# A change to a kernel

A Trainium2 kernel in raw Bass. Each change is traced through the code before it is run; then its result is given, and at the end why.

## The inputs

The reference program's inputs, by name, type and shape:

~~~text
x: float32 [4, 256, 128]
ctx_1024: float32 [4, 256, 128]
mask_BxS2_bf0: bool [4, 256]
L0_xattn_Wq: float32 [128, 128]
L0_xattn_bq: float32 [128]
L0_xattn_Wk: float32 [128, 128]
L0_xattn_bk: float32 [128]
L0_xattn_Wv: float32 [128, 128]
L0_xattn_bv: float32 [128]
L0_xattn_Wo: float32 [128, 128]
L0_xattn_bo: float32 [128]
L0_ffn_k0: bool [256, 512]
L0_ffn_k1: bool [512, 512]
L0_ffn_k2: bool [512, 128]
L0_ffn_s0: float32 []
L0_ffn_s1: float32 []
L0_ffn_s2: float32 []
~~~

## The kernel

This version passes the check below. Parts that the changes do not touch are left out, as marked.

~~~python
from contextlib import ExitStack
import concourse.bass as bass
from concourse import mybir
import numpy as np
ALU = mybir.AluOpType
ACT = mybir.ActivationFunctionType
AX = mybir.AxisListType
F32 = mybir.dt.float32
BF16 = mybir.dt.bfloat16
F16 = mybir.dt.float16
U8 = mybir.dt.uint8
P = 128
B, T, C = 4, 256, 128
H, HD = 16, 8
NB = T // P
FH = 512
KC = FH // P
EPS = 1e-5
PARTS = 3
SLOTS = 8
EXTRA = SLOTS - 1
MASKF = PARTS
SROWS = SLOTS * HD
PAIRS = H // 2
QPART, KPART = (0, 1, 2, 0, 1, 2, 0), (0, 0, 0, 1, 1, 1, 2)
G = 4
NG = B * H // G
GPB = H // G
VW = 32
LNS = 2.0 ** 11
S0S = 2.0 ** -4
S1S = 2.0 ** -9
OUTS = 16.0
RINGED = ("T", "Q", "K", "V", "M", "N1", "N1b", "N2", "N3", "N4", "Fa", "Fb", "Ga", "Gb", "O")
POST = (
    dict(N1=0, N1b=1, N2=3, N3=5, N3x=5, N4=9, Fa=12, Fb=13, Ga=18, Ga2=19, Gb=22, Gb2=24, O=26),
    dict(N1=0, N1b=1, N2=4, N3=5, N3x=5, N4=9, Fa=11, Fb=14, Ga=18, Ga2=19, Gb=21, Gb2=25, O=28),
    dict(N1=1, N1b=1, N2=3, N3=5, N3x=5, N4=9, Fa=12, Fb=12, Ga=18, Ga2=21, Gb=22, Gb2=23, O=28),
    dict(N1=0, N1b=0, N2=2, N3=4, N3x=4, N4=6, Fa=7, Fb=7, Ga=9, Ga2=10, Gb=10, Gb2=10, O=12),
)
LATER = {
    "act": dict(V=0, N4=1, Fa=1, Fb=1, Ga2=0, Gb2=0, X1=0, X3=0),
    "dve": dict(Q=0, K=1, V=2, N1=1, N1b=1, N3=1, N3x=3, N4=1, Fa=2, Fb=2, Ga2=1, Gb2=1, O=1),
    "pool": dict(N3=3),
}
MLAG = 2
PREP = (
    dict(L=-1, Lx=-1, K=-1, T=-1, Q=-1, V=-1, X0=-1, X1=-1, X2=-1, X3=-1, X4=-1, Y=-1),
    dict(L=-1, Lx=-1, T=0, Q=1, K=0, V=1, X0=1, X1=2, X2=4, X3=7, X4=7, Y=7),
    dict(L=0, Lx=3, T=5, Q=7, K=8, V=9, X0=10, X1=11, X2=12, X3=13, X4=13, Y=13),
    dict(L=7, Lx=9, T=11, Q=13, K=14, V=15, X0=16, X1=17, X2=18, X3=19, X4=20, Y=22),
)
WSTEPS = (5, 7, 9, 12, 13, 15, 17, 21, 23)
Z1 = 13
FIRST = 2
LOADS = ((2, 4), (0,), (0, 3, 7), (0, 4))
WARM = 10
WARM2 = 6
LAG0, GROW, LAG = 11, 8, 13
PVLAG = 2
NSEL = FIRST * PARTS * 2 + 2
S1N, S2N, MN, PN = 2, 2, 3, 8
def program(nc, d):
# ... lines 64 to 66 left out
    side = {}
    def at(step, *task):
        side.setdefault(step, []).append(task)
    for b in range(B):
        for kind, step in PREP[b].items():
# ... lines 72 to 84 left out
    steps = sorted(x for x in side if x >= 0)
    def tasks_at(engine, step):
        if step == -1:
            return side[-1]
        return [(kind, b) for s in range(step + 1) for kind, b in side.get(s, [])
                if s + LATER.get(engine, {}).get(kind, 0) == step]
    last_step = max(max(steps) + 3, exp_step[-1] + PVLAG + 2)
    order = [t for s in range(-1, last_step + 1) for t in side.get(s, []) if t[0] in RINGED]
    slot_of, before, last, used = {}, {}, {}, {}
    for n, t in enumerate(order):
        step = next(s for s in side if t in side[s])
        k = min(range(MN + (S1N if step > heads else 0)), key=lambda k: (last.get(k, -1), k))
        before[t] = order[last[k]] if k in last else "maxima" if k >= MN else None
        slot_of[t] = (k, used.get(k, 0))
        last[k], used[k] = n, used.get(k, 0) + 1
    with ExitStack() as ctx:
        def sb(name, shape, dt):
            return ctx.enter_context(nc.sbuf_tensor(name, shape, dt))
        def sem(name):
            return ctx.enter_context(nc.semaphore(name))
        s1 = [ctx.enter_context(nc.psum_tensor(f"s1_{i}", [P, 512], F32)) for i in range(S1N)]
        s2 = [ctx.enter_context(nc.psum_tensor(f"s2_{i}", [P, 512], F32)) for i in range(S2N)]
        pv = ctx.enter_context(nc.psum_tensor("pv", [P, 512], F32))
        misc = [ctx.enter_context(nc.psum_tensor(f"misc{i}", [P, 512], F32)) for i in range(MN)] + s1
        x_sb = sb("x_sb", [P, B, NB, C], F32)
# ... lines 110 to 118 left out
        sel = sb("sel", [FIRST * 2 * HD, NSEL, P], BF16)
        rot = sb("rot", [P, 4, T], F32)
        mask8 = sb("mask8", [B, T], U8)
        maskb = sb("maskb", [B, T], BF16)
# ... lines 123 to 135 left out
        mv1 = sb("mv1", [P, B * NB, 2], F32)
        ve1 = sb("ve1", [P, B * NB], F32)
        rs1 = sb("rs1", [P, B * NB], F32)
        xn = sb("xn", [P, B, NB, C], F32)
# ... lines 140 to 144 left out
        parts = sb("parts", [P, B, 2, PARTS, T], BF16)
        warm = sb("warm", [P, 512], BF16)
        ones = sb("ones", [1, T], BF16)
        qs = sb("qs", [P, B, PAIRS, T], BF16)
        ks = sb("ks", [P, B, PAIRS, T], BF16)
        va = sb("va", [P, B, NB, H, VW], F32)
        pt = sb("pt", [P, PN, NB, T], F32)
        mx = sb("mx", [P, NG, NB, G], F32)
        mr = sb("mr", [P, NG, 2, NB, G], F32)
        mh = sb("mh", [P, NG, NB, G, PARTS], BF16)
        mT = sb("mT", [2 * PARTS, NG, 2, T], BF16)
        attU = sb("attU", [P, 2, GPB, T], F32)
        rden = sb("rden", [P, B, NB, H], F32)
        att = sb("att", [P, B, NB, C], F32)
        attT = sb("attT", [P, B, T], F32)
        x1 = sb("x1", [P, B, NB, C], F32)
        st2 = sb("st2", [P, B * NB, 6], F32)
        mv2 = sb("mv2", [P, B * NB, 2], F32)
        ve2 = sb("ve2", [P, B * NB], F32)
        rs2 = sb("rs2", [P, B * NB], F32)
        ln2 = sb("ln2", [P, B, NB, C], F32)
# ... lines 166 to 175 left out
        sel_in = sem("sel_in")
        small_in, identb_in, wq_in, wk_in, wvo_in, rotq_in, rotk_in = (
            sem(n) for n in ("small_in", "identb_in", "wq_in", "wk_in", "wvo_in", "rotq_in", "rotk_in"))
        mask_in, maskT_in, k0_in, k1_in, k2_in = (sem(n) for n in ("mask_in", "maskT_in", "k0_in", "k1_in", "k2_in"))
        extra_out, mask_out = sem("extra_out"), sem("mask_out")
        parts_out = [sem(f"parts_out{b}") for b in range(B)]
        stack_in = [[sem(f"stack_in{b}_{c}") for c in range(len(LOADS[b]))] for b in range(B)]
        shift_in = [sem(f"shift_in{g}") for g in range(NG)]
        out_done = sem("out_done")
        misc_full = [sem(f"misc_full{i}") for i in range(MN + S1N)]
        names = ("half_set", "va_set", "keep_done", "warm_set", "maskb_done",
                 "stats1", "aggr1", "var1", "rstd1", "xn_done", "xb_done",
                 "ones_set", "stack_full", "first_k", "first_q", "xT_done", "rcq_done", "rck_done", "va_done",
                 "w0_step", "w0_done", "w1_done", "w2_done", "alpha_step",
                 "s1_full", "max_done", "m_step", "mparts_done", "mT_done", "s2_full", "exp_done",
                 "pv_full", "attU_done", "rden_done", "att_done", "attT_done", "x1_done", "stats2", "aggr2",
                 "var2", "rstd2", "ln2_done", "lnh_done", "lnl_done", "r1h_done", "r1l_done", "r2h_done",
                 "r2l_done", "o_done")
        S = {n: sem(n) for n in names}
        split_q0, split_k0 = sem("split_q0"), sem("split_k0")
        split_done = [(split_q0, split_k0)] + [(x, x) for x in (sem(f"split{b}") for b in range(1, B))]
        sm = lambda n: S[n]
        block = ctx.enter_context(nc.Block())
        @block.sync
        def _(sp):
            sp.dma_start(x_sb[:, 0], d["x"][:, 0]).then_inc(x_first, 16)
            sp.dma_start(wk, d["wqk"][:, 2 * C:4 * C]).then_inc(wk_in, 16)
            sp.dma_start(rot[:, 2:4], d["rot"][:, 2:4]).then_inc(rotk_in, 16)
            sp.dma_start(wq, d["wqk"][:, 0:2 * C]).then_inc(wq_in, 16)
            sp.dma_start(rot[:, 0:2], d["rot"][:, 0:2]).then_inc(rotq_in, 16)
            sp.dma_start(mask8[:], d["mask"]).then_inc(mask_in, 16)
            sp.dma_start(sel[:], d["sel"]).then_inc(sel_in, 16)
            sp.dma_start(wvo[:], d["wvo"]).then_inc(wvo_in, 16)
            sp.dma_start(x_sb[:, 1:], d["x"][:, 1:]).then_inc(x_rest, 16)
            sp.dma_start(cT[:, 1:], d["ctx"][:, 1:]).then_inc(c_rest, 16)
            sp.dma_start(d["scr"][:, :, :, EXTRA].rearrange("b i p t -> b (i p) t"),
                         d["extra"].unsqueeze(0).to_broadcast([B, 2 * P, T])).then_inc(extra_out, 16)
            sp.dma_start(identb[:], d["identb"]).then_inc(identb_in, 16)
            sp.dma_start(k0[:], d["k0"].rearrange("(i p) f -> p i f", p=P)).then_inc(k0_in, 16)
            sp.dma_start(maskT[:], d["maskT"]).then_inc(maskT_in, 16)
            sp.wait_ge(sm("maskb_done"), 1)
            sp.wait_ge(extra_out, 16)
            sp.dma_start(d["scr"][:, 1, :, EXTRA].rearrange("b (h e) t -> e b h t", e=HD)[MASKF],
                         maskb[:].unsqueeze(1).to_broadcast([B, H, T])).then_inc(mask_out, 16)
            def split_part(i, b, part):
                sp.wait_ge(split_done[b][i], (2, 4, 5)[part])
            def store_parts(b):
                q, k = d["scr"][b, 0], d["scr"][b, 1]
                split_part(1, b, 0)
                sp.dma_start(k[:, 0:3], parts[:, b, 1, 0:1].to_broadcast([P, 3, T])).then_inc(parts_out[b], 16)
                split_part(0, b, 0)
                sp.dma_start(q[:, 6:7], parts[:, b, 0, 0:1]).then_inc(parts_out[b], 16)
                split_part(1, b, 1)
                sp.dma_start(k[:, 3:6], parts[:, b, 1, 1:2].to_broadcast([P, 3, T])).then_inc(parts_out[b], 16)
                split_part(1, b, 2)
                sp.dma_start(k[:, 6:7], parts[:, b, 1, 2:3]).then_inc(parts_out[b], 16)
                split_part(0, b, 2)
                sp.dma_start(q[:, 0:6].rearrange("p (m s) t -> p m (s t)", m=2),
                             parts[:, b, 0].rearrange("p s t -> p (s t)").unsqueeze(1).to_broadcast([P, 2, 3 * T]))\
                    .then_inc(parts_out[b], 16)
            def load_stacks(b, c):
                q, k = d["scr"][b, 0], d["scr"][b, 1]
                js = slice(LOADS[b][c], (LOADS[b] + (PAIRS,))[c + 1])
                if b == 0 and c == 0:
                    sp.wait_ge(mask_out, 16)
                sp.wait_ge(parts_out[b], 5 * 16)
                sp.dma_start(ks[:, b, js], k.rearrange("(j e) s t -> (e s) j t", e=2 * HD)[:, js]).then_inc(stack_in[b][c], 16)
                sp.dma_start(qs[:, b, js], q.rearrange("(j e) s t -> (e s) j t", e=2 * HD)[:, js]).then_inc(stack_in[b][c], 16)
            def shift(g):
                b, h0 = divmod(G * g, H)
                sp.wait_ge(sm("mT_done"), g + 1)
                for par in range(2):
                    r = SROWS * par + EXTRA
                    sp.dma_start(qs[r:r + SLOTS * (PARTS - 1) + 1:SLOTS, b, h0 // 2:(h0 + G) // 2],
                                 mT[PARTS * par:PARTS * (par + 1), g]).then_inc(shift_in[g], 16)
            def store(b):
                sp.wait_ge(sm("o_done"), b + 1)
                sp.dma_start(d["out"][:, b], o_sb[:, b]).then_inc(out_done, 16)
            for s in range(-1, last_step + 1):
# ... lines 255 to 259 left out
                for kind, b in side.get(s, []):
# ... lines 261 to 264 left out
                    if kind == "Z" and b == (0, len(LOADS[0]) - 1):
                        sp.dma_start(k1[:], d["k1"].rearrange("(k p) f -> p k f", p=P)).then_inc(k1_in, 16)
                        sp.dma_start(k2[:], d["k2"].rearrange("(k p) f -> p k f", p=P)).then_inc(k2_in, 16)
            sp.wait_ge(out_done, 16 * B)
        def split(eng, b, i, step):
            done = split_done[b][i % 2]
            of = slice(0, 2) if i == 2 else slice(i, i + 1)
            r, rest = rq[:, b, of], rr[:, b, of]
            part = [parts[:, b, of, k] for k in range(PARTS)]
            copy = eng.copy if eng is nc.scalar else eng.tensor_copy if eng is nc.vector else None
            if step == 0:
                if i != 1:
                    eng.wait_ge(sm("rcq_done"), 2 * b + 2)
                if i != 0:
                    eng.wait_ge(sm("rck_done"), 2 * b + 2)
                ins = eng.tensor_tensor(r, rca[:, b, of], rcb[:, b, of], ALU.add)
            else:
                eng.wait_ge(done, step)
                if step == 1:
                    ins = copy(part[0], r)
                if step == 2:
                    ins = eng.tensor_tensor(rest, r, part[0], ALU.subtract)
                if step == 3:
                    ins = copy(part[1], rest)
                if step == 4:
                    ins = eng.tensor_tensor(part[2], rest, part[1], ALU.subtract)
            ins.then_inc(done, 1)
        @block.tensor
        def _(pe):
            def bank(task):
                k, _ = slot_of[task]
                return misc[k], misc_full[k]
            def claim(task):
                k, _ = slot_of[task]
                if before[task] == "maxima":
                    pe.wait_ge(sm("max_done"), heads)
                elif before[task]:
                    kind, b = before[task]
                    reader, count = {
                        "T": ("xT_done", b + 1), "Q": ("rcq_done", 2 * b + 2), "K": ("rck_done", 2 * b + 2),
                        "V": ("va_done", b + 1), "M": ("mT_done", b + 1),
                        "N1": ("att_done", NB * b + 1), "N1b": ("att_done", NB * b + 2),
                        "N2": ("attT_done", b + 1), "N3": ("x1_done", b + 1), "N4": ("lnl_done", b + 1),
                        "Fa": ("r1l_done", 2 * b + 1), "Fb": ("r1l_done", 2 * b + 2),
                        "Ga": ("r2l_done", 2 * b + 1), "Gb": ("r2l_done", 2 * b + 2), "O": ("o_done", b + 1),
                    }[kind]
                    pe.wait_ge(sm(reader), count)
                return misc[k], misc_full[k]
            def T_(b):
                pe.wait_ge(sm("xn_done"), b + 1)
                if b == 0:
                    pe.wait_ge(small_in, 16)
                ps, full = claim(("T", b))
                for n in range(NB):
                    mm = pe.transpose(ps[:, n * P:(n + 1) * P], xn[:, b, n], ident[:])
                mm.then_inc(full, 1)
            def QK_(b, kind):
                if kind == "Q":
                    pe.wait_ge(sm("xT_done"), b + 1)
                else:
                    pe.wait_ge(c_in[b], 16)
                if b == 0:
                    pe.wait_ge(wq_in if kind == "Q" else wk_in, 16)
                ps, full = claim((kind, b))
                w, of = (wq, xT) if kind == "Q" else (wk, cT)
                for r in range(2):
                    mm = pe.matmul(ps[:, r * T:(r + 1) * T], w[:, r * C:(r + 1) * C], of[:, b], start=True, stop=True)
                mm.then_inc(full, 1)
            def V_(b):
                if b == 0:
                    pe.wait_ge(wvo_in, 16)
                pe.wait_ge(c_in[b], 16)
                ps, full = claim(("V", b))
                for n in range(NB):
                    mm = pe.matmul(ps[:, n * C:(n + 1) * C], cT[:, b, n * P:(n + 1) * P], wv[:], start=True, stop=True)
                mm.then_inc(full, 1)
            def M_(g):
                pe.wait_ge(sm("mparts_done"), g + 1)
                ps, full = claim(("M", g))
                out = ps[:].bitcast(BF16)
                if g == 0:
                    pe.wait_ge(identb_in, 16)
                for m in range(2):
                    for n in range(NB):
                        at_ = (m * NB + n) * P
                        mm = pe.transpose(out[0:2 * PARTS, at_:at_ + P],
                                          mh[:, g, n, 2 * m:2 * m + 2].rearrange("p g k -> p (g k)"), identb[:])
                mm.then_inc(full, 1)
            def first_stack(j):
                rows = slice(0, FIRST * 2 * HD)
                def select(ps, i, at_):
                    for k in range(PARTS):
                        if j == 0:
                            pe.wait_ge((split_q0, split_k0)[i], (2, 4, 5)[k])
                        pe.matmul(ps, sel[:, at_ + k], parts[rows, 0, i, k], start=(k == 0), stop=False)
                if j == 0:
                    pe.wait_ge(sel_in, 16)
                kps = (s1[0], s2[0])[j][:, 0:T]
                select(kps, 1, PARTS * j)
                if j == 0:
                    pe.wait_ge(sm("maskb_done"), 1)
                    pe.wait_ge(sm("ones_set"), 1)
                pe.matmul(kps, sel[0:B, NSEL - 2], maskb[:], start=False, stop=False)
                pe.matmul(kps, sel[0:1, NSEL - 1], ones[:], start=False, stop=True).then_inc(sm("stack_full"), 1)
                qps = (s2[1], pv)[j][:, 0:T]
                select(qps, 0, PARTS * (FIRST + j))
                pe.matmul(qps, sel[0:1, NSEL - 2], ones[:], start=False, stop=True).then_inc(sm("stack_full"), 1)
            def rows(h):
                r = SROWS * (h % 2)
                return slice(r, r + SROWS)
            def score_max(i, n):
                b, h = divmod(i, H)
                if n == 0:
                    if i < 2 * FIRST and i % 2 == 0:
                        pe.wait_ge(sm("first_k"), i // 2 + 1)
                        pe.wait_ge(sm("first_q"), i // 2 + 1)
                    if h % 2 == 0 and h // 2 in LOADS[b]:
                        pe.wait_ge(stack_in[b][LOADS[b].index(h // 2)], 2 * 16)
# ... lines 383 to 386 left out
                if n == NB - 1:
                    mm.then_inc(sm("s1_full"), 1)
            def score_exp(i, n):
                b, h = divmod(i, H)
                if n == 0:
                    if i % G == 0:
                        pe.wait_ge(shift_in[i // G], 2 * 16)
                    if i >= S2N:
                        pe.wait_ge(sm("exp_done"), i - S2N + 1)
                mm = pe.matmul(s2[i % S2N][:, n * T:(n + 1) * T], ks[rows(h), b, h // 2, n * P:(n + 1) * P],
                               qs[rows(h), b, h // 2], start=True, stop=True)
                if n == NB - 1:
                    mm.then_inc(sm("s2_full"), 1)
            def values(g, n):
                b, h0 = divmod(G * g, H)
                if n == 0:
                    pe.wait_ge(sm("exp_done"), G * (g + 1))
                    pe.wait_ge(sm("va_done"), b + 1)
                    if g == 0:
                        pe.wait_ge(sm("va_set"), 1)
                        pe.wait_ge(sm("keep_done"), 1)
                    if g >= 1:
# ... lines 409 to 412 left out
                if n == NB - 1:
                    mm.then_inc(sm("pv_full"), 1)
            def N1_(b, n):
                pe.wait_ge(sm("attU_done"), GPB * (b + 1))
                ps, full = claim(("N1" if n == 0 else "N1b", b))
                for q in range(GPB):
                    mm = pe.transpose(ps[:, q * P:(q + 1) * P], attU[:, b % 2, q, n * P:(n + 1) * P], ident[:])
                mm.then_inc(full, 1)
            def N2_(b):
                ps, full = claim(("N2", b))
                for n in range(NB):
                    pe.wait_ge(sm("att_done"), NB * b + n + 1)
                    mm = pe.transpose(ps[:, n * P:(n + 1) * P], att[:, b, n], ident[:])
                mm.then_inc(full, 1)
            def N3_(b):
                pe.wait_ge(sm("attT_done"), b + 1)
                ps, full = claim(("N3", b))
                for n in range(NB):
                    mm = pe.matmul(ps[:, n * C:(n + 1) * C], attT[:, b, n * P:(n + 1) * P], wo[:], start=True, stop=True)
                mm.then_inc(full, 1)
            def N4_(b):
                ps, full = claim(("N4", b))
                for n in range(NB):
                    pe.wait_ge(sm("ln2_done"), NB * b + n + 1)
                    mm = pe.transpose(ps[:, n * P:(n + 1) * P], ln2[:, b, n], ident[:])
                mm.then_inc(full, 1)
            def F_(b, f):
                if b == 0 and f == 0:
                    pe.wait_ge(sm("w0_done"), 1)
                ps, full = claim(("Fa" if f == 0 else "Fb", b))
                for o in range(2):
                    w = w0[:, (2 * f + o) * P:(2 * f + o + 1) * P]
                    for part, done in ((lnh, "lnh_done"), (lnl, "lnl_done")):
                        pe.wait_ge(sm(done), b + 1)
                        mm = pe.matmul(ps[:, o * T:(o + 1) * T], w, part[:, b % 2], start=part is lnh, stop=part is lnl)
                mm.then_inc(full, 1)
            def G_(b, f, o):
                kind = ("Ga", "Gb")[f]
# ... lines 451 to 459 left out
                if o == 1:
                    mm.then_inc(full, 1)
            def O_(b):
                if b == 0:
                    pe.wait_ge(sm("w2_done"), 1)
                ps, full = claim(("O", b))
                for n in range(NB):
                    for part, done in ((r2h, "r2h_done"), (r2l, "r2l_done")):
                        for k in range(KC):
                            pe.wait_ge(sm(done), 2 * b + k // 2 + 1)
                            mm = pe.matmul(ps[:, n * C:(n + 1) * C], part[:, b % 2, k, n * P:(n + 1) * P], w2[:, k],
                                           start=(part is r2h and k == 0), stop=(part is r2l and k == KC - 1))
                mm.then_inc(full, 1)
            tasks = {"T": T_, "Q": lambda b: QK_(b, "Q"), "K": lambda b: QK_(b, "K"), "V": V_, "M": M_,
                     "N1": lambda b: N1_(b, 0), "N1b": lambda b: N1_(b, 1), "N2": N2_, "N3": N3_, "N4": N4_,
# ... lines 475 to 478 left out
                pe.matmul(s1[0][:], warm[:, 0:P], warm[:], start=True, stop=True)
            for kind, b in tasks_at("pe", -1):
                if kind in tasks:
                    tasks[kind](b)
            for _ in range(WARM2):
                pe.matmul(s1[0][:], warm[:, 0:P], warm[:], start=True, stop=True)
            for j in range(FIRST):
                first_stack(j)
            for s in range(last_step + 1):
                for n in range(NB):
                    if s < heads:
                        score_max(s, n)
                    if s in exp_at:
                        score_exp(exp_at[s], n)
# ... lines 493 to 500 left out
        def _(v):
            def open_(task):
                k, use = slot_of[task]
                v.wait_ge(misc_full[k], use + 1)
                return misc[k]
            def norm1(b):
                v.wait_ge(x_in[b], 16)
                for n in range(NB):
                    v.bn_stats(st1[:, b * NB + n], x_sb[:, b, n]).then_inc(sm("stats1"), 1)
                v.wait_ge(sm("stats1"), NB * (b + 1))
                for n in range(NB):
                    v.bn_aggr(mv1[:, b * NB + n], st1[:, b * NB + n]).then_inc(sm("aggr1"), 1)
            def norm1b(b):
                v.wait_ge(sm("rstd1"), b + 1)
                for n in range(NB):
                    i = b * NB + n
                    ins = v.tensor_scalar(xn[:, b, n], x_sb[:, b, n], mv1[:, i, 0:1], rs1[:, i:i + 1], ALU.subtract, ALU.mult)
                ins.then_inc(sm("xn_done"), 1)
            def rope(b, kind):
                i = 0 if kind == "Q" else 1
                if b == 0:
                    v.wait_ge((rotq_in, rotk_in)[i], 16)
                    v.wait_ge(small_in, 16)
                ps = open_((kind, b))
                done = sm("rcq_done" if kind == "Q" else "rck_done")
                v.scalar_tensor_tensor(rca[:, b, i], ps[:, 0:T], qkbias[:, 2 * i:2 * i + 1], rot[:, 2 * i], ALU.add, ALU.mult)\
                    .then_inc(done, 1)
                v.scalar_tensor_tensor(rcb[:, b, i], ps[:, T:2 * T], qkbias[:, 2 * i + 1:2 * i + 2], rot[:, 2 * i + 1],
                                       ALU.add, ALU.mult).then_inc(done, 1)
            def maximum(i):
                g, j = divmod(i, G)
                v.wait_ge(sm("s1_full"), i + 1)
                v.tensor_reduce(mx[:, g, :, j], s1[i % S1N][:].rearrange("p (n t) -> p n t", n=NB), AX.X, ALU.max)\
                    .then_inc(sm("max_done"), 1)
            def N1_(b, n):
                ps = open_(("N1" if n == 0 else "N1b", b))
                heads_ = ps[:].rearrange("p (h w) -> p h w", w=VW)
                v.reciprocal(rden[:, b, n], heads_[:, :, HD]).then_inc(sm("rden_done"), 1)
                v.wait_ge(sm("rden_done"), NB * b + n + 1)
                v.tensor_tensor(att[:, b, n].rearrange("p (h e) -> p h e", h=H), heads_[:, :, 0:HD],
                                rden[:, b, n].unsqueeze(2).to_broadcast([P, H, HD]), ALU.mult).then_inc(sm("att_done"), 1)
            def N3_(b):
                ps = open_(("N3", b))
                v.wait_ge(sm("xb_done"), b + 1)
                v.tensor_tensor(x1[:, b].rearrange("p n c -> p (n c)"), ps[:, 0:NB * C], xb[:, b].rearrange("p n c -> p (n c)"),
                                ALU.add).then_inc(sm("x1_done"), 1)
                v.wait_ge(sm("x1_done"), b + 1)
                for n in range(NB):
                    v.bn_stats(st2[:, b * NB + n], x1[:, b, n]).then_inc(sm("stats2"), 1)
                v.wait_ge(sm("stats2"), NB * (b + 1))
                for n in range(NB):
                    v.bn_aggr(mv2[:, b * NB + n], st2[:, b * NB + n]).then_inc(sm("aggr2"), 1)
            def N3b_(b):
                v.wait_ge(sm("rstd2"), b + 1)
                for n in range(NB):
                    i = b * NB + n
                    v.tensor_scalar(ln2[:, b, n], x1[:, b, n], mv2[:, i, 0:1], rs2[:, i:i + 1], ALU.subtract, ALU.mult)\
                        .then_inc(sm("ln2_done"), 1)
            def N4_(b):
                ps = open_(("N4", b))
                v.wait_ge(sm("lnh_done"), b + 1)
                v.scalar_tensor_tensor(lnl[:, b % 2], ps[:, 0:T], LNS, lnh[:, b % 2], ALU.mult, ALU.subtract).then_inc(sm("lnl_done"), 1)
            def relu_lo(b, f, kinds, hi, lo, hi_done, lo_done):
                ps = open_((kinds[f], b))
                v.wait_ge(sm(hi_done), 2 * b + f + 1)
                v.scalar_tensor_tensor(lo[:, b % 2, 2 * f:2 * f + 2].rearrange("p k t -> p (k t)"), ps[:], 0.0,
                                       hi[:, b % 2, 2 * f:2 * f + 2].rearrange("p k t -> p (k t)"), ALU.max, ALU.subtract)\
                    .then_inc(sm(lo_done), 1)
            def O_(b):
                ps = open_(("O", b))
                if b == 0:
                    v.wait_ge(sm("alpha_step"), 3)
                v.scalar_tensor_tensor(o_sb[:, b].rearrange("p n c -> p (n c)"), ps[:, 0:NB * C], alpha[:, 2:3],
                                       x1[:, b].rearrange("p n c -> p (n c)"), ALU.mult, ALU.add).then_inc(sm("o_done"), 1)
            def first_k(j):
                v.wait_ge(sm("stack_full"), 2 * j + 1)
                v.tensor_copy(ks[:, 0, j], (s1[0], s2[0])[j][:, 0:T]).then_inc(sm("first_k"), 1)
            tasks = {"L": norm1, "Lx": norm1b, "Q": lambda b: rope(b, "Q"), "K": lambda b: rope(b, "K"),
                     "N1": lambda b: N1_(b, 0), "N1b": lambda b: N1_(b, 1), "N3": N3_, "N3x": N3b_, "N4": N4_,
                     "Fa": lambda b: relu_lo(b, 0, ("Fa", "Fb"), r1h, r1l, "r1h_done", "r1l_done"),
                     "Fb": lambda b: relu_lo(b, 1, ("Fa", "Fb"), r1h, r1l, "r1h_done", "r1l_done"),
                     "Ga2": lambda b: relu_lo(b, 0, ("Ga", "Gb"), r2h, r2l, "r2h_done", "r2l_done"),
                     "Gb2": lambda b: relu_lo(b, 1, ("Ga", "Gb"), r2h, r2l, "r2h_done", "r2l_done"), "O": O_}
            norm1(0)
            norm1b(0)
            rope(0, "K")
            for step in range(3):
                split(nc.vector, 0, 1, step)
            rope(0, "Q")
            for step in range(3, 5):
                split(nc.vector, 0, 1, step)
            v.wait_ge(mask_in, 16)
            v.tensor_scalar(maskb[:], mask8[:], -3.0e38, None, ALU.mult).then_inc(sm("maskb_done"), 1)
            norm1(1)
            norm1b(1)
            first_k(0)
            first_k(1)
            for s in range(last_step + 1):
                if s < heads:
                    maximum(s)
                for kind, b in tasks_at("dve", s):
                    if kind in tasks:
                        tasks[kind](b)
        @block.scalar
        def _(a):
            a.dma_start(cT[:, 0], d["ctx"][:, 0]).then_inc(c_first, 16)
            a.dma_start(small[:], d["small"]).then_inc(small_in, 16)
            def open_(task):
                k, use = slot_of[task]
                a.wait_ge(misc_full[k], use + 1)
                return misc[k]
            def T_(b):
                ps = open_(("T", b))
                a.copy(xT[:, b], ps[:, 0:T]).then_inc(sm("xT_done"), 1)
            def V_(b):
                ps = open_(("V", b))
                a.copy(va[:, b, :, :, 0:HD].rearrange("p n h e -> p (n h) e"),
                       ps[:, 0:NB * C].rearrange("p (h e) -> p h e", e=HD)).then_inc(sm("va_done"), 1)
            def M_(g):
                ps = open_(("M", g))
                a.copy(mT[:, g].rearrange("p m t -> p (m t)"), ps[:].bitcast(BF16)[0:2 * PARTS, 0:2 * T]).then_inc(sm("mT_done"), 1)
            def exponential(i):
                a.wait_ge(sm("s2_full"), i + 1)
                if i >= PN:
                    a.wait_ge(sm("pv_full"), (i - PN) // G + 1)
                a.activation(pt[:, i % PN].rearrange("p n t -> p (n t)"), s2[i % S2N][:], ACT.Exp).then_inc(sm("exp_done"), 1)
            def attU_copy(g):
                b = g // GPB
                if b >= 2 and g % GPB == 0:
                    a.wait_ge(sm("att_done"), NB * (b - 1))
                a.wait_ge(sm("pv_full"), g + 1)
                a.copy(attU[:, b % 2, g % GPB], pv[:, 0:T]).then_inc(sm("attU_done"), 1)
            def N2_(b):
                ps = open_(("N2", b))
                a.activation(attT[:, b], ps[:, 0:T], ACT.Identity, bias=bv, scale=1.0).then_inc(sm("attT_done"), 1)
            def N4_(b):
                ps = open_(("N4", b))
                if b >= 2:
                    a.wait_ge(sm("r1h_done"), 2 * (b - 1))
                a.activation(lnh[:, b % 2], ps[:, 0:T], ACT.Copy, scale=LNS).then_inc(sm("lnh_done"), 1)
            def relu_hi(b, f, kinds, hi, hi_done):
                ps = open_((kinds[f], b))
                a.activation(hi[:, b % 2, 2 * f:2 * f + 2].rearrange("p k t -> p (k t)"), ps[:], ACT.Relu)\
                    .then_inc(sm(hi_done), 1)
            def w12(k):
                if k == 0:
                    a.wait_ge(k1_in, 16)
                    a.wait_ge(sm("w0_step"), 5)
                if k < KC:
                    a.activation(w1[:, k], k1[:, k], ACT.Identity, bias=sgn[:, 7:8], scale=sgn[:, 6:7]).then_inc(sm("w1_done"), 1)
                else:
                    a.wait_ge(k2_in, 16)
                    a.wait_ge(sm("half_set"), 2)
                    a.activation(w2[:].rearrange("p k c -> p (k c)"), k2[:].rearrange("p k c -> p (k c)"), ACT.Identity,
                                 bias=minus1[:], scale=2.0).then_inc(sm("w2_done"), 1)
            tasks = {"V": V_, "w1": w12, "w2": w12, "X1": lambda b: split(nc.scalar, b, 2, 1), "X3": lambda b: split(nc.scalar, b, 2, 3), "T": T_, "M": M_, "N2": N2_, "N4": N4_,
                     "Fa": lambda b: relu_hi(b, 0, ("Fa", "Fb"), r1h, "r1h_done"),
                     "Fb": lambda b: relu_hi(b, 1, ("Fa", "Fb"), r1h, "r1h_done"),
                     "Ga2": lambda b: relu_hi(b, 0, ("Ga", "Gb"), r2h, "r2h_done"),
                     "Gb2": lambda b: relu_hi(b, 1, ("Ga", "Gb"), r2h, "r2h_done")}
            def first_q(j):
                a.wait_ge(sm("stack_full"), 2 * j + 2)
                a.copy(qs[:, 0, j], (s2[1], pv)[j][:, 0:T]).then_inc(sm("first_q"), 1)
            T_(0)
            split(nc.scalar, 0, 0, 1)
            split(nc.scalar, 0, 0, 3)
            V_(0)
            for j in range(FIRST):
                first_q(j)
            for s in range(last_step + 1):
                if s in exp_at:
                    exponential(exp_at[s])
                e = exp_at.get(s - PVLAG - 1, 0)
# ... lines 674 to 678 left out
        @block.gpsimd
        def _(p):
            p.memset(warm[:], 0.0).then_inc(sm("warm_set"), 1)
            p.memset(ones[:], 1.0).then_inc(sm("ones_set"), 1)
            p.memset(half[:], -0.5).then_inc(sm("half_set"), 1)
            p.memset(minus1[:], -1.0).then_inc(sm("half_set"), 1)
            def rstd(b, mv, ve, out, aggr, var):
                cols = slice(NB * b, NB * (b + 1))
                p.wait_ge(sm(aggr), NB * (b + 1))
                p.tensor_scalar(ve[:, cols], mv[:, cols, 1], EPS, None, ALU.add).then_inc(sm(var), 1)
                p.wait_ge(sm(var), b + 1)
                return p.tensor_tensor(out, ve[:, cols], half[:, cols], ALU.pow)
            p.wait_ge(sm("half_set"), 1)
            def norm1(b):
                rstd(b, mv1, ve1, rs1[:, NB * b:NB * (b + 1)], "aggr1", "var1").then_inc(sm("rstd1"), 1)
            norm1(0)
            split(nc.gpsimd, 0, 0, 0)
            split(nc.gpsimd, 0, 0, 2)
            split(nc.gpsimd, 0, 0, 4)
            norm1(1)
            p.memset(va[:, :, :, :, HD + 1:VW], 0.0).then_inc(sm("va_set"), 1)
            p.wait_ge(small_in, 16)
            n = 0
            def step(ins):
                nonlocal n
                n += 1
                ins.then_inc(sm("w0_step"), 1)
                p.wait_ge(sm("w0_step"), n)
            step(p.tensor_scalar(sgn[:, 0:2], sc[:, 0:2], 0.0, 2.0, ALU.is_ge, ALU.mult))
# ... lines 708 to 710 left out
            step(p.tensor_scalar(sgn[:, 7:8], sgn[:, 3:4], -S1S, None, ALU.mult))
            p.tensor_tensor(alpha[:, 0:1], sgn[:, 4:5], sgn[:, 5:6], ALU.mult).then_inc(sm("alpha_step"), 1)
            p.wait_ge(sm("alpha_step"), 1)
            p.tensor_tensor(alpha[:, 1:2], alpha[:, 0:1], sc[:, 2:3], ALU.mult).then_inc(sm("alpha_step"), 1)
            p.wait_ge(sm("alpha_step"), 2)
            p.tensor_scalar(alpha[:, 2:3], alpha[:, 1:2], OUTS, None, ALU.mult).then_inc(sm("alpha_step"), 1)
            p.wait_ge(k0_in, 16)
            step(p.tensor_scalar(w0d[:], k0[:], sgn[:, 2:3], 2 * S0S, ALU.mult, ALU.mult))
            p.tensor_tensor(w0[:], w0d[:, 0], w0d[:, 1], ALU.subtract).then_inc(sm("w0_done"), 1)
            def xb_(b):
                p.wait_ge(x_in[b], 16)
                for n_ in range(NB):
                    ins = p.tensor_tensor(xb[:, b, n_], x_sb[:, b, n_], bob[:], ALU.add)
                ins.then_inc(sm("xb_done"), 1)
            def shift_parts(g):
                p.wait_ge(sm("max_done"), G * (g + 1))
                out = [mh[:, g, :, :, k] for k in range(PARTS)]
                p.tensor_scalar(out[0], mx[:, g], -1.0, None, ALU.mult).then_inc(sm("m_step"), 1)
                p.wait_ge(sm("m_step"), 4 * g + 1)
                p.tensor_tensor(mr[:, g, 0], mx[:, g], out[0], ALU.add).then_inc(sm("m_step"), 1)
                p.wait_ge(sm("m_step"), 4 * g + 2)
                p.tensor_scalar(out[1], mr[:, g, 0], -1.0, None, ALU.mult).then_inc(sm("m_step"), 1)
                p.wait_ge(sm("m_step"), 4 * g + 3)
                p.tensor_tensor(mr[:, g, 1], mr[:, g, 0], out[1], ALU.add).then_inc(sm("m_step"), 1)
                p.wait_ge(sm("m_step"), 4 * g + 4)
                p.tensor_scalar(out[2], mr[:, g, 1], -1.0, None, ALU.mult).then_inc(sm("mparts_done"), 1)
            def keep_column():
                p.wait_ge(maskT_in, 16)
                p.tensor_scalar(va[:, :, :, :, HD].rearrange("p b n h -> p (b n) h"),
                                maskT[:].rearrange("p b n -> p (b n)").unsqueeze(2).to_broadcast([P, B * NB, H]),
                                -1.0, 1.0, ALU.mult, ALU.add).then_inc(sm("keep_done"), 1)
            def N3_(b):
                cols = slice(b * NB, (b + 1) * NB)
                rstd(b, mv2, ve2, rs2[:, cols], "aggr2", "var2").then_inc(sm("rstd2"), 1)
            for s in range(last_step + 1):
                if s % G == G - 1 and s < heads:
                    shift_parts(s // G)
                for kind, b in tasks_at("pool", s):
                    if kind in ("X0", "X2", "X4"):
                        split(nc.gpsimd, b, 2, int(kind[1]))
                    if kind == "L":
                        norm1(b)
                    if kind == "keep":
                        keep_column()
                    if kind == "xb":
                        xb_(b)
                    if kind == "N3":
                        N3_(b)
def rotation_tables():
# ... lines 760 to 767 left out
    rows = []
# ... lines 769 to 771 left out
    table = np.stack([np.tile(r, (H, 1)) for r in rows], axis=1)
    return np.ascontiguousarray(table.astype(f))
def selections():
    s = np.zeros((FIRST * 2, HD, NSEL, 2, HD, SLOTS), np.float32)
    for j in range(FIRST):
        for par in range(2):
            for e in range(HD):
                for slot in range(EXTRA):
                    s[2 * j + par, e, PARTS * j + KPART[slot], par, e, slot] = 1
                    s[2 * j + par, e, PARTS * (FIRST + j) + QPART[slot], par, e, slot] = 1
    s[0, 0, NSEL - 2, :, MASKF, EXTRA] = 1
    s[0, 0, NSEL - 1, :, :PARTS, EXTRA] = 1
    return s.reshape(FIRST * 2 * HD, NSEL, P)
def kernel(**inputs):
    import concourse.bacc as bacc
    import ml_dtypes
    from concourse.bass_utils import run_bass_kernel_spmd
    g = {k: np.asarray(v) for k, v in inputs.items()}
    swap = np.arange(C).reshape(-1, 2)[:, ::-1].reshape(-1)
    wq, wk, bq, bk = (g[f"L0_xattn_{n}"] for n in ("Wq", "Wk", "bq", "bk"))
    extra = np.zeros((2, H, HD, T), np.float32)
    extra[0, :, MASKF] = 1
    extra[1, :, :PARTS] = 1
    extra = extra.reshape(2 * P, T)
    arrays = {
        "x": g["x"].reshape(B, NB, P, C).transpose(2, 0, 1, 3), "ctx": g["ctx_1024"].transpose(2, 0, 1), "mask": g["mask_BxS2_bf0"],
        "maskT": g["mask_BxS2_bf0"].reshape(B, NB, P).transpose(2, 0, 1),
        "wqk": np.concatenate([wq, wq[:, swap], wk, wk[:, swap]], axis=1),
        "wvo": np.concatenate([g["L0_xattn_Wv"], g["L0_xattn_Wo"]], axis=1),
        "small": np.concatenate([
            np.eye(P, dtype=np.float32), np.broadcast_to(g["L0_xattn_bo"], (P, C)),
            np.stack([bq, bq[swap], bk, bk[swap], g["L0_xattn_bv"]], axis=1),
            np.broadcast_to(np.stack([g["L0_ffn_s0"], g["L0_ffn_s1"], g["L0_ffn_s2"]]), (P, 3))], axis=1),
        "k0": g["L0_ffn_k0"], "k1": g["L0_ffn_k1"], "k2": g["L0_ffn_k2"],
        "identb": np.eye(P).astype(ml_dtypes.bfloat16), "extra": extra.astype(ml_dtypes.bfloat16),
        "rot": rotation_tables(), "sel": selections().astype(ml_dtypes.bfloat16),
    }
    arrays = {k: np.ascontiguousarray(v) for k, v in arrays.items()}
    nc = bacc.Bacc("TRN2", target_bir_lowering=False, num_devices=1)
    d = {k: nc.dram_tensor(f"in_{k}", v.shape, mybir.dt.from_np(v.dtype), kind="ExternalInput").ap()
         for k, v in arrays.items()}
    d["scr"] = nc.dram_tensor("scr", (B, 2, P, SLOTS, T), BF16, kind="Internal").ap()
    d["out"] = nc.dram_tensor("out", (P, B, NB, C), F32, kind="ExternalOutput").ap()
    program(nc, d)
    r = run_bass_kernel_spmd(nc, [{f"in_{k}": v for k, v in arrays.items()}], core_ids=[0])
    return np.ascontiguousarray(r.results[0]["out"].transpose(1, 2, 0, 3)).reshape(B, T, C)
~~~

## The check

Each version is built for the chip and then run in the instruction-level simulator with its race detector on. The run must end, and the outputs must be finite and agree with the reference within bounds. A version can fail by a data race, a semaphore race, a deadlock, NaN or inf, wrong values, a read of memory that it has not written, or a refusal by the build. The simulator fills memory that was never written with NaN and refuses most reads of bytes that still belong to an earlier tile.

## Change 1, to the kernel above

~~~diff
--- before.py
+++ after.py
@@ -150,7 +150,7 @@
         va = sb("va", [P, B, NB, H, VW], F32)
         pt = sb("pt", [P, PN, NB, T], F32)
         mx = sb("mx", [P, NG, NB, G], F32)
-        mr = sb("mr", [P, NG, 2, NB, G], F32)
+        mr = sb("mr", [P, NG, NB, G], F32)
         mh = sb("mh", [P, NG, NB, G, PARTS], BF16)
         mT = sb("mT", [2 * PARTS, NG, 2, T], BF16)
         attU = sb("attU", [P, 2, GPB, T], F32)
@@ -185,7 +185,7 @@
         misc_full = [sem(f"misc_full{i}") for i in range(MN + S1N)]
         names = ("half_set", "va_set", "keep_done", "warm_set", "maskb_done",
                  "stats1", "aggr1", "var1", "rstd1", "xn_done", "xb_done",
-                 "ones_set", "stack_full", "first_k", "first_q", "xT_done", "rcq_done", "rck_done", "va_done",
+                 "ones_set", "k_stack_full", "q_stack_full", "first_k", "first_q", "xT_done", "rcq_done", "rck_done", "va_done",
                  "w0_step", "w0_done", "w1_done", "w2_done", "alpha_step",
                  "s1_full", "max_done", "m_step", "mparts_done", "mT_done", "s2_full", "exp_done",
                  "pv_full", "attU_done", "rden_done", "att_done", "attT_done", "x1_done", "stats2", "aggr2",
@@ -350,25 +350,30 @@
                         mm = pe.transpose(out[0:2 * PARTS, at_:at_ + P],
                                           mh[:, g, n, 2 * m:2 * m + 2].rearrange("p g k -> p (g k)"), identb[:])
                 mm.then_inc(full, 1)
-            def first_stack(j):
+            def first_stacks():
                 rows = slice(0, FIRST * 2 * HD)
-                def select(ps, i, at_):
-                    for k in range(PARTS):
-                        if j == 0:
-                            pe.wait_ge((split_q0, split_k0)[i], (2, 4, 5)[k])
-                        pe.matmul(ps, sel[:, at_ + k], parts[rows, 0, i, k], start=(k == 0), stop=False)
-                if j == 0:
-                    pe.wait_ge(sel_in, 16)
-                kps = (s1[0], s2[0])[j][:, 0:T]
-                select(kps, 1, PARTS * j)
-                if j == 0:
-                    pe.wait_ge(sm("maskb_done"), 1)
-                    pe.wait_ge(sm("ones_set"), 1)
-                pe.matmul(kps, sel[0:B, NSEL - 2], maskb[:], start=False, stop=False)
-                pe.matmul(kps, sel[0:1, NSEL - 1], ones[:], start=False, stop=True).then_inc(sm("stack_full"), 1)
-                qps = (s2[1], pv)[j][:, 0:T]
-                select(qps, 0, PARTS * (FIRST + j))
-                pe.matmul(qps, sel[0:1, NSEL - 2], ones[:], start=False, stop=True).then_inc(sm("stack_full"), 1)
+                kps = [(s1[0], s2[0])[j][:, 0:T] for j in range(FIRST)]
+                qps = [(s2[1], pv)[j][:, 0:T] for j in range(FIRST)]
+                pe.wait_ge(sel_in, 16)
+                pe.wait_ge(sm("maskb_done"), 1)
+                pe.wait_ge(sm("ones_set"), 1)
+                for j in range(FIRST):
+                    pe.matmul(kps[j], sel[0:B, NSEL - 2], maskb[:], start=True, stop=False)
+                    pe.matmul(kps[j], sel[0:1, NSEL - 1], ones[:], start=False, stop=False)
+                    pe.matmul(qps[j], sel[0:1, NSEL - 2], ones[:], start=True, stop=False)
+                for k in range(PARTS):
+                    pe.wait_ge(split_k0, (2, 4, 5)[k])
+                    for j in range(FIRST):
+                        mm = pe.matmul(kps[j], sel[:, PARTS * j + k], parts[rows, 0, 1, k], start=False, stop=(k == PARTS - 1))
+                        if k == PARTS - 1:
+                            mm.then_inc(sm("k_stack_full"), 1)
+                for k in range(PARTS):
+                    pe.wait_ge(split_q0, (2, 4, 5)[k])
+                    for j in range(FIRST):
+                        mm = pe.matmul(qps[j], sel[:, PARTS * (FIRST + j) + k], parts[rows, 0, 0, k], start=False,
+                                       stop=(k == PARTS - 1))
+                        if k == PARTS - 1:
+                            mm.then_inc(sm("q_stack_full"), 1)
             def rows(h):
                 r = SROWS * (h % 2)
                 return slice(r, r + SROWS)
@@ -482,8 +487,7 @@
                     tasks[kind](b)
             for _ in range(WARM2):
                 pe.matmul(s1[0][:], warm[:, 0:P], warm[:], start=True, stop=True)
-            for j in range(FIRST):
-                first_stack(j)
+            first_stacks()
             for s in range(last_step + 1):
                 for n in range(NB):
                     if s < heads:
@@ -573,7 +577,7 @@
                 v.scalar_tensor_tensor(o_sb[:, b].rearrange("p n c -> p (n c)"), ps[:, 0:NB * C], alpha[:, 2:3],
                                        x1[:, b].rearrange("p n c -> p (n c)"), ALU.mult, ALU.add).then_inc(sm("o_done"), 1)
             def first_k(j):
-                v.wait_ge(sm("stack_full"), 2 * j + 1)
+                v.wait_ge(sm("k_stack_full"), j + 1)
                 v.tensor_copy(ks[:, 0, j], (s1[0], s2[0])[j][:, 0:T]).then_inc(sm("first_k"), 1)
             tasks = {"L": norm1, "Lx": norm1b, "Q": lambda b: rope(b, "Q"), "K": lambda b: rope(b, "K"),
                      "N1": lambda b: N1_(b, 0), "N1b": lambda b: N1_(b, 1), "N3": N3_, "N3x": N3b_, "N4": N4_,
@@ -581,19 +585,19 @@
                      "Fb": lambda b: relu_lo(b, 1, ("Fa", "Fb"), r1h, r1l, "r1h_done", "r1l_done"),
                      "Ga2": lambda b: relu_lo(b, 0, ("Ga", "Gb"), r2h, r2l, "r2h_done", "r2l_done"),
                      "Gb2": lambda b: relu_lo(b, 1, ("Ga", "Gb"), r2h, r2l, "r2h_done", "r2l_done"), "O": O_}
+            v.memset(va[:, :, :, :, HD + 1:VW], 0.0).then_inc(sm("va_set"), 1)
             norm1(0)
             norm1b(0)
             rope(0, "K")
             for step in range(3):
                 split(nc.vector, 0, 1, step)
             rope(0, "Q")
-            for step in range(3, 5):
-                split(nc.vector, 0, 1, step)
-            v.wait_ge(mask_in, 16)
-            v.tensor_scalar(maskb[:], mask8[:], -3.0e38, None, ALU.mult).then_inc(sm("maskb_done"), 1)
-            norm1(1)
-            norm1b(1)
+            split(nc.vector, 0, 0, 0)
+            split(nc.vector, 0, 1, 3)
+            split(nc.vector, 0, 1, 4)
+            split(nc.vector, 0, 0, 2)
             first_k(0)
+            split(nc.vector, 0, 0, 4)
             first_k(1)
             for s in range(last_step + 1):
                 if s < heads:
@@ -659,7 +663,7 @@
                      "Ga2": lambda b: relu_hi(b, 0, ("Ga", "Gb"), r2h, "r2h_done"),
                      "Gb2": lambda b: relu_hi(b, 1, ("Ga", "Gb"), r2h, "r2h_done")}
             def first_q(j):
-                a.wait_ge(sm("stack_full"), 2 * j + 2)
+                a.wait_ge(sm("q_stack_full"), j + 1)
                 a.copy(qs[:, 0, j], (s2[1], pv)[j][:, 0:T]).then_inc(sm("first_q"), 1)
             T_(0)
             split(nc.scalar, 0, 0, 1)
@@ -692,11 +696,8 @@
             def norm1(b):
                 rstd(b, mv1, ve1, rs1[:, NB * b:NB * (b + 1)], "aggr1", "var1").then_inc(sm("rstd1"), 1)
             norm1(0)
-            split(nc.gpsimd, 0, 0, 0)
-            split(nc.gpsimd, 0, 0, 2)
-            split(nc.gpsimd, 0, 0, 4)
-            norm1(1)
-            p.memset(va[:, :, :, :, HD + 1:VW], 0.0).then_inc(sm("va_set"), 1)
+            p.wait_ge(mask_in, 16)
+            p.tensor_scalar(maskb[:], mask8[:], -3.0e38, None, ALU.mult).then_inc(sm("maskb_done"), 1)
             p.wait_ge(small_in, 16)
             n = 0
             def step(ins):
@@ -725,15 +726,12 @@
             def shift_parts(g):
                 p.wait_ge(sm("max_done"), G * (g + 1))
                 out = [mh[:, g, :, :, k] for k in range(PARTS)]
-                p.tensor_scalar(out[0], mx[:, g], -1.0, None, ALU.mult).then_inc(sm("m_step"), 1)
-                p.wait_ge(sm("m_step"), 4 * g + 1)
-                p.tensor_tensor(mr[:, g, 0], mx[:, g], out[0], ALU.add).then_inc(sm("m_step"), 1)
-                p.wait_ge(sm("m_step"), 4 * g + 2)
-                p.tensor_scalar(out[1], mr[:, g, 0], -1.0, None, ALU.mult).then_inc(sm("m_step"), 1)
-                p.wait_ge(sm("m_step"), 4 * g + 3)
-                p.tensor_tensor(mr[:, g, 1], mr[:, g, 0], out[1], ALU.add).then_inc(sm("m_step"), 1)
-                p.wait_ge(sm("m_step"), 4 * g + 4)
-                p.tensor_scalar(out[2], mr[:, g, 1], -1.0, None, ALU.mult).then_inc(sm("mparts_done"), 1)
+                p.tensor_scalar(out[0], mx[:, g], 1.0, None, ALU.mult).then_inc(sm("m_step"), 1)
+                p.wait_ge(sm("m_step"), 3 * g + 1)
+                p.tensor_tensor(mr[:, g], mx[:, g], out[0], ALU.subtract).then_inc(sm("m_step"), 1)
+                p.tensor_tensor(out[1], mx[:, g], out[0], ALU.subtract).then_inc(sm("m_step"), 1)
+                p.wait_ge(sm("m_step"), 3 * g + 3)
+                p.tensor_tensor(out[2], mr[:, g], out[1], ALU.subtract).then_inc(sm("mparts_done"), 1)
             def keep_column():
                 p.wait_ge(maskT_in, 16)
                 p.tensor_scalar(va[:, :, :, :, HD].rearrange("p b n h -> p (b n) h"),
@@ -780,7 +778,7 @@
                     s[2 * j + par, e, PARTS * j + KPART[slot], par, e, slot] = 1
                     s[2 * j + par, e, PARTS * (FIRST + j) + QPART[slot], par, e, slot] = 1
     s[0, 0, NSEL - 2, :, MASKF, EXTRA] = 1
-    s[0, 0, NSEL - 1, :, :PARTS, EXTRA] = 1
+    s[0, 0, NSEL - 1, :, :PARTS, EXTRA] = -1
     return s.reshape(FIRST * 2 * HD, NSEL, P)
 def kernel(**inputs):
     import concourse.bacc as bacc
@@ -791,7 +789,7 @@
     wq, wk, bq, bk = (g[f"L0_xattn_{n}"] for n in ("Wq", "Wk", "bq", "bk"))
     extra = np.zeros((2, H, HD, T), np.float32)
     extra[0, :, MASKF] = 1
-    extra[1, :, :PARTS] = 1
+    extra[1, :, :PARTS] = -1
     extra = extra.reshape(2 * P, T)
     arrays = {
         "x": g["x"].reshape(B, NB, P, C).transpose(2, 0, 1, 3), "ctx": g["ctx_1024"].transpose(2, 0, 1), "mask": g["mask_BxS2_bf0"],
~~~

### Trace

1. The diff, hunk by hunk.
- `mr` loses its middle dimension of 2 and becomes `[P, NG, NB, G]`.
- Semaphore `stack_full` is replaced by `k_stack_full` and `q_stack_full`.
- `first_stack(j)` becomes `first_stacks()`. It uses the same banks (`s1[0]`, `s2[0]`, `s2[1]`, `pv`), puts the mask and ones matmuls first, then K parts, then Q parts.
- `first_k` waits `k_stack_full >= j + 1`; `first_q` waits `q_stack_full >= j + 1`.
- Vector prologue: gains the `va` memset and splits (0,0,0), (0,0,2), (0,0,4); loses the `maskb` write, `norm1(1)` and `norm1b(1)`.
- Pool prologue: gains the `maskb` write; loses three splits, `norm1(1)` and the `va` memset.
- `shift_parts` now forms +max parts, with `m_step` counted 3 per group.
- Both the ones row of `sel` and the host `extra[1]` change from 1 to -1.

2. PSUM groups in `first_stacks`. `kps[0]` in `s1[0]` gets `start=True` from the mask matmul, then the ones row, then three parts, the last with `stop`. `kps[1]` (`s2[0]`), `qps[0]` (`s2[1]`) and `qps[1]` (`pv`) are each in their own bank. Can interleaving clear another group's written bits? The Trainium skill's PSUM page says a first matmul clears only its own 2 KiB bank, and four banks hold four groups. The warm matmuls in `s1[0]` come earlier on the same queue, and the new `start=True` overwrites them in the 256 columns used.

3. Readers of those banks. K part 2 for j=0 raises `k_stack_full` to 1, and j=1 raises it to 2. `first_k(0)` reads `s1[0]` at 1, when PE has only `s2[0]`, `s2[1]` and `pv` left to write. `first_q(0)` reads `s2[1]` at `q_stack_full` 1 while PE writes `pv`. The page on TensorE states that matmuls complete in program order, so each increment covers the earlier parts of its group. `score_max(0, 0)` waits `first_k >= 1` and `first_q >= 1` before its write; its remaining lines are left out.

4. The split chain for Q. Vector does `rope(0, "Q")`, giving `rcq_done` = 2, and split (0,0,0) waits for 2 and raises `split_q0` to 1. ACT step 1 raises it to 2. Vector step 2 waits 2 and gives 3; ACT step 3 gives 4; Vector step 4 waits 4 and gives 5. Does Vector block itself? Before step 2 it runs K steps 3 and 4, whose `split_k0` waits of 3 and 4 are met by its own earlier increments. `first_k(0)` stands between Q steps 2 and 4, and needs `split_k0` 5, which is already issued. PE finishes K before it waits on Q, so there is no cycle here.

5. `maskb` on Pool. The write follows `norm1(0)`, which needs `aggr1` 2 from Vector, and `mask_in`. It needs nothing from `first_stacks`. PE waits `maskb_done` and `ones_set`; SP waits `maskb_done` before its DMA. The operands are SBUF, so Pool may access them. Closed by `pe.wait_ge(sm("maskb_done"), 1)`.

6. `va` memset on Vector. It writes columns `HD + 1:VW`; ACT writes `0:HD` and Pool writes `HD`. These ranges are disjoint, and `values` waits on `va_set` and `keep_done` for g=0.

7. The removed `norm1(1)` calls carry semaphore counts. Who now does the work for b=1? The printed entry is still `PREP[1] = dict(L=-1, Lx=-1, T=0, ...)`; no hunk moves it. `PREP` is fed through a loop whose lines 72 to 84 are left out; the diff does not touch them.
Vector's step loop starts at s=0 and uses `tasks_at("dve", s)`. For a step other than -1 that returns `for s in range(step + 1) for kind, b in side.get(s, [])`, whose lowest key is 0. Entries under -1 are therefore never returned to it. Pool's loop has the same range. The Vector and Pool prologues are printed, three lines of Pool's apart, and neither calls `tasks_at(..., -1)`; only b=0 is normalised there.

8. Counts by hand. After the prologue: `stats1` = 2, `aggr1` = 2, `var1` = 1, `rstd1` = 1, `xn_done` = 1.
At s=0, Vector does `maximum(0)`, then the task L for b=2, since `PREP[2]` has `L=0`. `norm1(2)` issues two `bn_stats`, so `stats1` reaches 4, then runs `v.wait_ge(sm("stats1"), NB * (b + 1))`, which asks for 6. The only other increments of `stats1` would come from later Vector instructions. Vector stops for ever at this wait.

9. The other engines confirm it. Pool at s=0 takes L for b=2 and waits `aggr1 >= 6` with the value at 2. PE at step 0 has T for b=1, and `T_` waits `xn_done >= 2`, with the value 1; the only incrementer is `norm1b`, which runs for b=1 nowhere. PE's exact task dispatch is left out, but Vector's own wait is enough. SP ends on `out_done` 64, which needs `o_done` from Vector.
Could a hidden line in the `side` construction have placed L for b=1 at step 0 or later? Then the earlier version would have run it twice, once explicitly, with `stats1` counts ahead of the waits. The printed values give -1, so the work is missing.

10. `shift_parts`. In group 0, `m_step` goes 1, then 2 and 3 from two independent instructions, and the wait for 3 needs both. In group 1 the waits are 4 and 6. The last group, g=15, waits 46 and 48. `out[0]` = bf16(max), `mr` = max - out[0], `out[1]` is its rounded form, `out[2]` = `mr` - `out[1]`. The sign moved to both `sel` and `extra`, so the product stays -max. `mr[:, g]` has the shape of `mx[:, g]`. This would be sound, but group 0 is called at s=3, after Pool has stopped.

11. Anything failing before the stall? The race candidates in steps 2 to 6 are ordered by named waits, the memory total only shrinks (`mr`), and no new operand is of a forbidden kind. The stall is certain on every schedule: `stats1` is short by two for batch 2 because batch 1's normalisation was dropped while its schedule stays at step -1. The forecast is a deadlock.

Verdict before the run: it deadlocks (chance of passing: 3 in 100).

### Result

The version deadlocked.

~~~text
DeadlockException: Deadlock detected!
simulate(): machine quiescent with 23 timeline(s) still parked — deadlock:
  core 0 I-1609: parked on SemWait { wait: SyncWait { sync_type: semaphore, id: 158, ant_name: Some("stats1"), wait_mode: sem_ge_imm, wait_value: Some(6), wait_reg: None }, receive_overhead_ns: 7 }
  core 0 I-1933: parked on SemWait { wait: SyncWait { sync_type: semaphore, id: 149, ant_name: Some("misc_full1"), wait_mode: sem_ge_imm, wait_value: Some(2), wait_reg: None }, receive_overhead_ns: 8 }
[cut]
~~~

## Trying a fix

Steps 7 and 8 found this: `stats1` parked on 6 is batch 2's wait, with batch 1's normalisation absent. `misc_full1` parked on 2 is likely ACT awaiting batch 1's transpose, as in step 9. Both prologues must supply batch 1 again; after the stack work, the new order survives.

~~~diff
--- before.py
+++ after.py
@@ -600,4 +600,6 @@
             split(nc.vector, 0, 0, 4)
             first_k(1)
+            norm1(1)
+            norm1b(1)
             for s in range(last_step + 1):
                 if s < heads:
@@ -699,4 +701,5 @@
             p.wait_ge(mask_in, 16)
             p.tensor_scalar(maskb[:], mask8[:], -3.0e38, None, ALU.mult).then_inc(sm("maskb_done"), 1)
+            norm1(1)
             p.wait_ge(small_in, 16)
             n = 0
~~~

`stats1` and `aggr1` reach 4, `rstd1` and `xn_done` reach 2, and batch 2 then meets its counts of 6. Pool waits for Vector's batch 1 statistics only after raising `maskb_done`, so `first_k(1)` cannot depend on that Pool wait and no cycle forms. The remaining risk is a fault in the sign change, the moved splits or the interleaved stacks that the early stop hid; their printed waits and values agree. Chance of passing: 88 in 100.

The patched version passed the check.

The run confirms that restoring batch 1's normalisation ends the stall, and that nothing later fails; it was not run on a chip. The patch cures the fault, but takes back part of the change: `maximum(0)` again stands behind batch 1 on Vector. "Both prologues must supply batch 1 again" is too strong: `PREP[1]` with `L=0, Lx=0` would likely serve too, though the `side` construction is partly left out. No run tested that.

## Why change 1 failed

The deciding rule, from the code, is that a cumulative wait needs every earlier batch's increments, and the step loops of Vector and Pool do not visit what the table puts at step -1. Before the change, the explicit prologue calls for batch 1 supplied those increments. A chip would hang too: the Trainium skill's page on debugging hangs names unsatisfiable semaphore waits as a cause (not run).

The trace in hindsight. The forecast was right, and by the real cause. Steps 7 and 8 decided it. The PE part of step 9 rested on left-out dispatch lines, as it said; the parked `misc_full1` wait fits it. Step 7 also depended on the left-out `side` loop, and the runs bear out its reading. The failing run did not test steps 2, 3 and 10 fully. The patched version keeps `first_stacks` and `shift_parts` as the change wrote them and passed, so the simulator accepts both; that settles nothing about a chip.

To carry over. When a change removes hand-placed prologue calls for one batch, check that another call still does that work, or that the schedule table places that batch at a step the engine loops concerned actually visit, and recount the cumulative semaphore at the next batch's wait.
